# Feed-forward rework: four shared hidden banks, vector-engine sign summation before one transpose pass, spike offset folded into the attention residual, and reordered squares, contraction and attention layer norm

A Trainium2 kernel in raw Bass, reviewed for correctness before it was run.

## The reference

~~~python
import numpy as np
import jax
import jax.numpy as jnp
def _softmax(x, axis=-1):
    return jax.nn.softmax(x, axis=axis)
def _gelu(x):
    return jax.nn.gelu(x, approximate=True)
def _silu(x):
    return jax.nn.silu(x)
def _sigmoid(x):
    return jax.nn.sigmoid(x)
def _layernorm(x, axis=-1, eps=1e-05):
    m = jnp.mean(x, axis=axis, keepdims=True)
    v = jnp.var(x, axis=axis, keepdims=True)
    return (x - m) / jnp.sqrt(v + eps)
def _scatter_add(tgt, idx, src, axis=0):
    return tgt.at[idx].add(src)
def _segment_sum(src, seg, n):
    return jax.ops.segment_sum(src, seg, n)
kernel_name = 'mk_macaron_d1_jaxref_r8_8792a2'
def setup_inputs(seed: int=0):
    np.random.seed(seed)
    _w = jnp.asarray
    def _L0_attn_setup():
        import jax, jax.numpy as jnp
        import numpy as np
        D = 128
        B = 4
        S = 512
        LN_EPS = 1e-05
        def _layer_norm(x, gamma, beta):
            mu = jnp.mean(x, axis=-1, keepdims=True)
            var = jnp.mean(jnp.square(x - mu), axis=-1, keepdims=True)
            return (x - mu) * jax.lax.rsqrt(var + LN_EPS) * gamma + beta
        key = jax.random.key(seed)
        ks = jax.random.split(key, 5)
        scale = 1.0 / np.sqrt(D)
        return {'hidden_states': jax.random.normal(ks[0], (B, S, D), dtype=jnp.float32), 'attention_mask': jnp.ones((B, S), dtype=jnp.int32), 'Wk': jax.random.normal(ks[1], (D, D), dtype=jnp.float32) * scale, 'bk': jnp.zeros((D,), dtype=jnp.float32), 'Wka': jax.random.normal(ks[2], (D, D), dtype=jnp.float32) * scale, 'bka': jnp.zeros((D,), dtype=jnp.float32), 'Wv': jax.random.normal(ks[3], (D, D), dtype=jnp.float32) * scale, 'bv': jnp.zeros((D,), dtype=jnp.float32), 'gamma': jnp.ones((D,), dtype=jnp.float32), 'beta': jnp.zeros((D,), dtype=jnp.float32)}
    _L0_attn_in = _L0_attn_setup()
    def _L0_ffn_setup():
        import jax, jax.numpy as jnp
        import numpy as np
        import math
        BETA = 0.9
        THRESHOLD = 1.0
        NUM_STEPS = 5
        ALPHA = 2.0
        @jax.custom_vjp
        def spike_fn(u):
            return (u > 0).astype(u.dtype)
        def _spike_fwd(u):
            return (spike_fn(u), u)
        def _spike_bwd(u, g):
            s = jnp.pi / 2.0 * ALPHA * u
            return (g * (ALPHA / 2.0) / (1.0 + s * s),)
        spike_fn.defvjp(_spike_fwd, _spike_bwd)
        key = jax.random.key(seed)
        k1, k2, k3 = jax.random.split(key, 3)
        n_embd = 128
        x = jax.random.normal(k1, (4, 256, n_embd), dtype=jnp.float32)
        W_fc = jax.random.normal(k2, (4 * n_embd, n_embd), dtype=jnp.float32) / math.sqrt(n_embd)
        W_proj = jax.random.normal(k3, (n_embd, 4 * n_embd), dtype=jnp.float32) / math.sqrt(4 * n_embd)
        return {'x': x, 'W_fc': W_fc, 'W_proj': W_proj}
    _L0_ffn_in = _L0_ffn_setup()
    _d = {'L0_attn_hidden_states': _L0_attn_in['hidden_states'], 'L0_attn_attention_mask': _L0_attn_in['attention_mask'], 'L0_attn_Wk': _L0_attn_in['Wk'], 'L0_attn_bk': _L0_attn_in['bk'], 'L0_attn_Wka': _L0_attn_in['Wka'], 'L0_attn_bka': _L0_attn_in['bka'], 'L0_attn_Wv': _L0_attn_in['Wv'], 'L0_attn_bv': _L0_attn_in['bv'], 'L0_attn_gamma': _L0_attn_in['gamma'], 'L0_attn_beta': _L0_attn_in['beta'], 'L0_ffn_W_fc': _L0_ffn_in['W_fc'], 'L0_ffn_W_proj': _L0_ffn_in['W_proj']}
    _x0 = _d['L0_attn_hidden_states']
    _d['L0_attn_hidden_states'] = jax.random.normal(jax.random.fold_in(jax.random.key(seed), 1), (8, 512, 128), dtype=_x0.dtype)
    del _x0
    return _d
def reference(L0_attn_hidden_states, L0_attn_attention_mask, L0_attn_Wk, L0_attn_bk, L0_attn_Wka, L0_attn_bka, L0_attn_Wv, L0_attn_bv, L0_attn_gamma, L0_attn_beta, L0_ffn_W_fc, L0_ffn_W_proj):
    def _L0_attn_ref(hidden_states, attention_mask, Wk, bk, Wka, bka, Wv, bv, gamma, beta):
        import jax, jax.numpy as jnp
        import numpy as np
        D = 128
        B = 4
        S = 512
        LN_EPS = 1e-05
        def _layer_norm(x, gamma, beta):
            mu = jnp.mean(x, axis=-1, keepdims=True)
            var = jnp.mean(jnp.square(x - mu), axis=-1, keepdims=True)
            return (x - mu) * jax.lax.rsqrt(var + LN_EPS) * gamma + beta
        h = _layer_norm(hidden_states, gamma, beta)
        d_model = h.shape[-1]
        keys = jnp.einsum('bsd,ed->bse', h, Wk) + bk
        values = jnp.einsum('bsd,ed->bse', h, Wv) + bv
        key_att = jnp.einsum('bsd,ed->bse', keys, Wka) + bka
        keys_weight = jnp.exp(key_att / jnp.sqrt(jnp.asarray(d_model, h.dtype)))
        keys_weight = keys_weight / jnp.cumsum(keys_weight, axis=1)
        pooled_keys = jnp.cumsum(keys_weight * keys, axis=1)
        return pooled_keys * values
    def _L0_ffn_ref(x, W_fc, W_proj):
        import jax, jax.numpy as jnp
        import numpy as np
        import math
        BETA = 0.9
        THRESHOLD = 1.0
        NUM_STEPS = 5
        ALPHA = 2.0
        @jax.custom_vjp
        def spike_fn(u):
            return (u > 0).astype(u.dtype)
        def _spike_fwd(u):
            return (spike_fn(u), u)
        def _spike_bwd(u, g):
            s = jnp.pi / 2.0 * ALPHA * u
            return (g * (ALPHA / 2.0) / (1.0 + s * s),)
        spike_fn.defvjp(_spike_fwd, _spike_bwd)
        h = jnp.square(jax.nn.relu(jnp.einsum('bsd,fd->bsf', x, W_fc)))
        y = jnp.einsum('bsf,df->bsd', h, W_proj)
        def step(mem, _):
            reset = jax.lax.stop_gradient(spike_fn(mem - THRESHOLD))
            mem_new = BETA * mem + y - reset * THRESHOLD
            spk = spike_fn(mem_new - THRESHOLD)
            return (mem_new, spk)
        mem0 = jnp.zeros_like(y)
        _, spks = jax.lax.scan(step, mem0, None, length=NUM_STEPS)
        return jnp.sum(spks, axis=0) / NUM_STEPS
    x = L0_attn_hidden_states
    x = x + 0.5 * _L0_ffn_ref(_layernorm(x, axis=-1), L0_ffn_W_fc, L0_ffn_W_proj)
    x = x + _L0_attn_ref(_layernorm(x, axis=-1), L0_attn_attention_mask, L0_attn_Wk, L0_attn_bk, L0_attn_Wka, L0_attn_bka, L0_attn_Wv, L0_attn_bv, L0_attn_gamma, L0_attn_beta)
    x = x + 0.5 * _L0_ffn_ref(_layernorm(x, axis=-1), L0_ffn_W_fc, L0_ffn_W_proj)
    return x
_drawn_inputs = setup_inputs
def setup_inputs(seed=0):
    import zlib
    import numpy as np
    out = dict(_drawn_inputs(seed))
    spreads = {'L0_attn_bk': (0.0, 0.1),
     'L0_attn_bka': (0.0, 0.1),
     'L0_attn_bv': (0.0, 0.1),
     'L0_attn_gamma': (1.0, 0.2),
     'L0_attn_beta': (0.0, 0.1)}
    factors = {}
    for name, (base, spread) in spreads.items():
        noise = np.random.default_rng([zlib.crc32(name.encode()), seed]).standard_normal(out[name].shape)
        drawn = base * np.exp(spread * noise) if base else spread * noise
        out[name] = jnp.asarray(drawn.astype(out[name].dtype))
    for name, factor in factors.items():
        out[name] = (out[name] * factor).astype(out[name].dtype)
    return out
~~~

## The kernel before

This version passed the check below.

~~~python
from contextlib import ExitStack
import numpy as np
import concourse.bass as bass
from concourse import mybir
P = 128
F32 = mybir.dt.float32
F32R = mybir.dt.float32r
BF16 = mybir.dt.bfloat16
ALU = mybir.AluOpType
ACT = mybir.ActivationFunctionType
LN_EPS = 1e-5
SPIKE_DECAY, SPIKE_THRESHOLD, SPIKE_STEPS = 0.9, 1.0, 5
FF_JOBS = [("first", b) for b in range(6)] + [("second", 0), ("first", 6), ("second", 1), ("first", 7)] + \
          [("second", b) for b in range(2, 8)]
ATT_STEP = [3, 4, 5, 6, 7, 8, 10, 12]
POOL_SQUARES = (0, 1)
class FeedForward:
    def __init__(self, i):
        self.layer, self.batch = FF_JOBS[i]
        self.lane, self.turn = i % 2, i // 2
def feed_forward(i):
    return [FeedForward(i)] if 0 <= i < len(FF_JOBS) else []
def attention(i):
    return [ATT_STEP.index(i)] if i in ATT_STEP else []
def spike_count(y):
    one = np.float32(SPIKE_THRESHOLD)
    mem, count = np.float32(0), 0
    for _ in range(SPIKE_STEPS):
        reset = np.float32(mem - one > 0)
        mem = np.float32(np.float32(np.float32(SPIKE_DECAY) * mem) + y) - reset * one
        count += int(mem - one > 0)
    return count
def spike_levels():
    levels = []
    for k in range(1, SPIKE_STEPS + 1):
        low, high = (int(np.float32(v).view(np.uint32)) for v in (0.1, 2.0))
        while high - low > 1:
            mid = (low + high) // 2
            if spike_count(np.uint32(mid).view(np.float32)) >= k:
                high = mid
            else:
                low = mid
        levels.append(np.uint32(low).view(np.float32))
    return levels
def sign_form(level):
    ulp = 2.0 ** (int(np.floor(np.log2(level))) - 23)
    middle2 = 2 * int(float(level) / ulp) + 1
    for k in range(1, 4096):
        scale = 2**23 + k
        product = scale * middle2
        bias = float(np.float32(product * ulp * 2.0**-24))
        off = abs(int(bias / ulp * 2.0**24) - product)
        if off < 2**21:
            return scale * 2.0**-23, -bias
    raise ValueError("no scale separates the two")
def macaron_kernel(nc, x, wk, bk, wka, bka, wv, bv, gamma, beta, w_fc, w_proj, out):
    NB, S, D = x.shape
    NT = S // P
    FF = w_fc.shape[0]
    NC = FF // P
    HALF = S // 2
    assert D == P and S == 512 and FF == 512
    assert sorted(FF_JOBS) == sorted((l, b) for l in ("first", "second") for b in range(NB))
    for b in range(NB):
        assert FF_JOBS.index(("first", b)) + 3 <= ATT_STEP[b] <= FF_JOBS.index(("second", b)) - 3
    KEY_SCALE = float(1.0 / np.sqrt(np.float32(D)))
    LEVELS = [sign_form(level) for level in spike_levels()]
    NL = len(LEVELS)
    RESIDUAL_STEP = 0.5 / SPIKE_STEPS
    ACT_SQUARES = [c for c in range(NC) if c not in POOL_SQUARES]
    STEPS = len(FF_JOBS) + 1
    FF_AFFINE, ATT_AFFINE = (1.0, LN_EPS), (1.0 + LN_EPS, LN_EPS * LN_EPS)
    with ExitStack() as ctx:
        def sb(name, shape, dtype=F32):
            return ctx.enter_context(nc.sbuf_tensor(name, shape, dtype))
        def sem(name):
            return ctx.enter_context(nc.semaphore(name))
        def bank(name):
            return ctx.enter_context(nc.psum_tensor(name, [P, 512], F32))
        LANES = (0, 1)
        KINDS = (0, 1, "att")
        hidden = [[bank(f"hidden{l}_{k}") for k in range(2)] for l in LANES]
        work = [bank(f"work{l}") for l in LANES]
        att_work, att_value = bank("att_work"), bank("att_value")
        ident = sb("ident", [P, P])
        ident16 = sb("ident16", [P, P], BF16)
        ones = sb("ones", [P, S])
        ones16 = sb("ones16", [P, S], BF16)
        offset16 = sb("offset16", [P, P], BF16)
        minus_half = sb("minus_half", [P, NT])
        fc_raw = sb("fc_raw", [P, NC, P])
        proj_raw = sb("proj_raw", [P, NC, P])
        att_raw = sb("att_raw", [P, 3, P])
        vectors = sb("vectors", [P, 5])
        fc_hi = sb("fc_hi", [P, NC, P], F32R)
        fc_lo = sb("fc_lo", [P, NC, P], F32R)
        proj_t = sb("proj_t", [P, NC, P])
        att_t = sb("att_t", [P, 3, P])
        kv_full = sb("kv_full", [P, 2, P])
        kv_hi = sb("kv_hi", [P, 2, P], F32R)
        kv_lo = sb("kv_lo", [P, 2, P], F32R)
        kv_bias = sb("kv_bias", [P, 2])
        key_bias = sb("key_bias", [P, 1])
        x_of = {k: [sb(f"x_{k}_{b}", [P, NT, P]) for b in range(NB)] for k in ("first", "att", "second", "out")}
        NEXT = {"first": "att", "second": "out"}
        stats = {k: sb(f"stats_{k}", [P, NT, 6]) for k in KINDS}
        moments = {k: sb(f"moments_{k}", [P, NT, 2]) for k in KINDS}
        neg_mean = {k: sb(f"neg_mean_{k}", [P, NT]) for k in KINDS}
        var_eps = {k: sb(f"var_eps_{k}", [P, NT]) for k in KINDS}
        rstd = {k: sb(f"rstd_{k}", [P, NT]) for k in KINDS}
        normed = {k: sb(f"normed_{k}", [P, NT, P]) for k in KINDS}
        in_hi = [sb(f"in_hi{l}", [P, S], F32R) for l in LANES]
        in_lo = [sb(f"in_lo{l}", [P, S], F32R) for l in LANES]
        relu = [sb(f"relu{l}", [P, NC, S]) for l in LANES]
        square = [sb(f"square{l}", [P, NC, S]) for l in LANES]
        signs = [sb(f"signs{l}", [P, NL, S], BF16) for l in LANES]
        att_hi = [sb(f"att_hi{k}", [P, S], F32R) for k in range(2)]
        att_lo = [sb(f"att_lo{k}", [P, S], F32R) for k in range(2)]
        key = [sb(f"key{k}", [P, S]) for k in range(2)]
        weight = [sb(f"weight{k}", [P, S]) for k in range(2)]
        weight_sum = [sb(f"weight_sum{k}", [P, S]) for k in range(2)]
        inv_sum = sb("inv_sum", [P, S])
        share = sb("share", [P, S])
        share_key = sb("share_key", [P, S])
        pooled = sb("pooled", [P, S])
        attended = sb("attended", [P, S])
        zeros_made, ident_made, ident16_made = sem("zeros_made"), sem("ident_made"), sem("ident16_made")
        consts_made = sem("consts_made")
        x_loaded = [sem(f"x_loaded{b}") for b in range(NB)]
        fc_loaded, proj_loaded, att_loaded = sem("fc_loaded"), sem("proj_loaded"), sem("att_loaded")
        vectors_loaded = sem("vectors_loaded")
        fc_turned, proj_turned, att_turned, beta_mm = (sem(n) for n in ("fc_turned", "proj_turned", "att_turned", "beta_mm"))
        fc_hi_made, fc_ready, proj_ready = sem("fc_hi_made"), sem("fc_ready"), sem("proj_ready")
        att_copied, kv_full_made = sem("att_copied"), sem("kv_full_made")
        kv_hi_made, kv_ready, bias_ready = sem("kv_hi_made"), sem("kv_ready"), sem("bias_ready")
        out_stored = sem("out_stored")
        def sems(name, kinds):
            return {k: sem(f"{name}_{k}") for k in kinds}
        stats_made, moments_made = sems("stats_made", KINDS), sems("moments_made", KINDS)
        ln_args_made, rstd_made = sems("ln_args_made", KINDS), sems("rstd_made", KINDS)
        normed_made = sems("normed_made", KINDS)
        turned, hi_made, lo_made = sems("turned", KINDS), sems("hi_made", KINDS), sems("lo_made", KINDS)
        hidden_made, relu_made = sems("hidden_made", LANES), sems("relu_made", LANES)
        squares_act, squares_pool = sems("squares_act", LANES), sems("squares_pool", LANES)
        y_made, count_made = sems("y_made", LANES), sems("count_made", LANES)
        signs_made = sems("signs_made", LANES)
        x_made = sems("x_made", ("att", "second", "out"))
        key_mm, value_mm, key_made, att_mm = sem("key_mm"), sem("value_mm"), sem("key_made"), sem("att_mm")
        weight_made, sum_made, inv_made = sem("weight_made"), sem("sum_made"), sem("inv_made")
        share_made, share_key_made = sem("share_made"), sem("share_key_made")
        pooled_made, attended_made, attended_turned = sem("pooled_made"), sem("attended_made"), sem("attended_turned")
        def flat(tile):
            return tile[:].rearrange("p t d -> p (t d)")
        x_tiles = x.rearrange("b (t p) d -> b p t d", p=P)
        out_tiles = out.rearrange("b (t p) d -> b p t d", p=P)
        block = ctx.enter_context(nc.Block())
        @block.sync
        def _(sp):
            sp.dma_start(x_of["first"][0][:], x_tiles[0]).then_inc(x_loaded[0], 16)
            sp.dma_start(fc_raw[:], w_fc.rearrange("(c p) d -> p c d", p=P)).then_inc(fc_loaded, 16)
            sp.dma_start(x_of["first"][1][:], x_tiles[1]).then_inc(x_loaded[1], 16)
            sp.dma_start(proj_raw[:], w_proj.rearrange("d (c f) -> d c f", f=P)).then_inc(proj_loaded, 16)
            for b in range(2, NB):
                sp.dma_start(x_of["first"][b][:], x_tiles[b]).then_inc(x_loaded[b], 16)
            for b in range(NB):
                sp.wait_ge(x_made["out"], b + 1)
                sp.dma_start(out_tiles[b], x_of["out"][b][:]).then_inc(out_stored, 16)
            sp.wait_ge(out_stored, 16 * NB)
        @block.gpsimd
        def _(pool):
            nc.gpsimd.memset(ident[:], 0.0).then_inc(zeros_made, 1)
            nc.gpsimd.memset(minus_half[:], -0.5).then_inc(zeros_made, 1)
            pool.wait_ge(zeros_made, 2)
            nc.gpsimd.affine_select(out=ident[:], in_=ident[:], compare_op=ALU.not_equal, fill=1.0,
                                    base=0, pattern=[[-1, P]], channel_multiplier=1).then_inc(ident_made, 1)
            def normalise(kind, turn, source):
                pool.wait_ge(ln_args_made[kind], 2 * (turn + 1))
                nc.gpsimd.tensor_tensor(rstd[kind][:], var_eps[kind][:], minus_half[:], ALU.pow).then_inc(rstd_made[kind], 1)
                pool.wait_ge(rstd_made[kind], turn + 1)
                if turn:
                    pool.wait_ge(turned[kind], turn)
                for t in range(NT):
                    nc.gpsimd.tensor_scalar(normed[kind][:, t, :], source[:, t, :], neg_mean[kind][:, t:t + 1],
                                            rstd[kind][:, t:t + 1], ALU.add, ALU.mult).then_inc(normed_made[kind], 1)
            def ff_normalise(j):
                normalise(j.lane, j.turn, x_of[j.layer][j.batch])
            def att_normalise(b):
                normalise("att", b, x_of["att"][b])
            def ff_squares(j):
                for c in POOL_SQUARES:
                    pool.wait_ge(relu_made[j.lane], NC * j.turn + c + 1)
                    nc.gpsimd.tensor_tensor(square[j.lane][:, c, :], relu[j.lane][:, c, :], relu[j.lane][:, c, :],
                                            ALU.mult).then_inc(squares_pool[j.lane], 1)
            def att_shares(b, half):
                cols = slice(half * HALF, (half + 1) * HALF)
                pool.wait_ge(inv_made, 2 * b + half + 1)
                nc.gpsimd.tensor_tensor(share[:, cols], weight[b % 2][:, cols], inv_sum[:, cols], ALU.mult).then_inc(share_made, 1)
                pool.wait_ge(share_made, 2 * b + half + 1)
                nc.gpsimd.tensor_tensor(share_key[:, cols], share[:, cols], key[b % 2][:, cols],
                                        ALU.mult).then_inc(share_key_made, 1)
            ff_normalise(FeedForward(0))
            for i in range(STEPS):
                for b in attention(i - 1):
                    att_shares(b, 0)
                for j in feed_forward(i + 1):
                    ff_normalise(j)
                for b in attention(i - 1):
                    att_shares(b, 1)
                for j in feed_forward(i):
                    ff_squares(j)
                for b in attention(i + 1):
                    att_normalise(b)
        @block.scalar
        def _(act):
            for k, w in enumerate((wk, wv, wka)):
                act.dma_start(att_raw[:, k, :], w).then_inc(att_loaded, 16)
            for k, v in enumerate((bk, bv, bka, gamma, beta)):
                act.dma_start(vectors[:, k:k + 1], v.rearrange("(p a) -> p a", a=1)).then_inc(vectors_loaded, 16)
            def ff_hi(j):
                act.wait_ge(turned[j.lane], j.turn + 1)
                nc.scalar.activation(in_hi[j.lane][:], work[j.lane][:], ACT.Copy).then_inc(hi_made[j.lane], 1)
            def ff_relu(j, c):
                act.wait_ge(hidden_made[j.lane], NC * j.turn + c + 1)
                nc.scalar.activation(relu[j.lane][:, c, :], hidden[j.lane][c % 2][:], ACT.Relu).then_inc(relu_made[j.lane], 1)
            def ff_squares(j):
                for c in ACT_SQUARES:
                    act.wait_ge(relu_made[j.lane], NC * j.turn + c + 1)
                    nc.scalar.activation(square[j.lane][:, c, :], relu[j.lane][:, c, :],
                                         ACT.Square).then_inc(squares_act[j.lane], 1)
            def ff_sign(j, k):
                if k == 0:
                    act.wait_ge(y_made[j.lane], j.turn + 1)
                scale, bias = LEVELS[k]
                nc.scalar.activation(signs[j.lane][:, k, :], work[j.lane][:], ACT.Sign, bias=bias,
                                     scale=scale).then_inc(signs_made[j.lane], 1)
            def att_part_hi(b):
                act.wait_ge(turned["att"], b + 1)
                nc.scalar.activation(att_hi[b % 2][:], att_work[:], ACT.Copy).then_inc(hi_made["att"], 1)
            def att_key(b):
                act.wait_ge(key_mm, b + 1)
                if b == 0:
                    act.wait_ge(bias_ready, 2)
                nc.scalar.activation(key[b % 2][:], att_work[:], ACT.Identity, bias=kv_bias[:, 0:1]).then_inc(key_made, 1)
            def att_weight(b):
                act.wait_ge(att_mm, b + 1)
                nc.scalar.activation(weight[b % 2][:], att_work[:], ACT.Exp, bias=key_bias[:, 0:1],
                                     scale=KEY_SCALE).then_inc(weight_made, 1)
            act.wait_ge(fc_turned, 1)
            nc.scalar.activation(flat(fc_hi), hidden[1][0][:], ACT.Copy).then_inc(fc_hi_made, 1)
            for i in range(STEPS):
                for j in feed_forward(i):
                    ff_hi(j)
                if i == 0:
                    act.wait_ge(proj_turned, 1)
                    nc.scalar.activation(flat(proj_t), hidden[1][1][:], ACT.Copy).then_inc(proj_ready, 1)
                for b in attention(i):
                    att_part_hi(b)
                for j in feed_forward(i - 1):
                    ff_sign(j, 0)
                for b in attention(i):
                    att_key(b)
                for c in range(NC):
                    for j in feed_forward(i - 1):
                        ff_sign(j, c + 1)
                    for j in feed_forward(i):
                        ff_relu(j, c)
                for b in attention(i):
                    att_weight(b)
                for j in feed_forward(i):
                    ff_squares(j)
        @block.vector
        def _(dve):
            def layer_norm(kind, turn, source, affine):
                for t in range(NT):
                    nc.vector.bn_stats(stats[kind][:, t, :], source[:, t, :]).then_inc(stats_made[kind], 1)
                for t in range(NT):
                    dve.wait_ge(stats_made[kind], NT * turn + t + 1)
                    nc.vector.bn_aggr(moments[kind][:, t, :], stats[kind][:, t, :]).then_inc(moments_made[kind], 1)
                if turn:
                    dve.wait_ge(normed_made[kind], NT * turn)
                dve.wait_ge(moments_made[kind], NT * (turn + 1))
                nc.vector.tensor_scalar(var_eps[kind][:], moments[kind][:, :, 1], *affine, ALU.mult,
                                        ALU.add).then_inc(ln_args_made[kind], 1)
                nc.vector.tensor_scalar(neg_mean[kind][:], moments[kind][:, :, 0], -1.0, None,
                                        ALU.mult).then_inc(ln_args_made[kind], 1)
            def ff_layer_norm(j):
                if j.layer == "first":
                    dve.wait_ge(x_loaded[j.batch], 16)
                else:
                    dve.wait_ge(x_made["second"], j.batch + 1)
                layer_norm(j.lane, j.turn, x_of[j.layer][j.batch], FF_AFFINE)
            def att_layer_norm(b):
                dve.wait_ge(x_made["att"], b + 1)
                layer_norm("att", b, x_of["att"][b], ATT_AFFINE)
            def ff_lo(j):
                dve.wait_ge(hi_made[j.lane], j.turn + 1)
                nc.vector.tensor_tensor(in_lo[j.lane][:], work[j.lane][:], in_hi[j.lane][:].bitcast(F32),
                                        ALU.subtract).then_inc(lo_made[j.lane], 1)
            def att_part_lo(b):
                dve.wait_ge(hi_made["att"], b + 1)
                nc.vector.tensor_tensor(att_lo[b % 2][:], att_work[:], att_hi[b % 2][:].bitcast(F32),
                                        ALU.subtract).then_inc(lo_made["att"], 1)
            def ff_add(j):
                dve.wait_ge(count_made[j.lane], j.turn + 1)
                nc.vector.scalar_tensor_tensor(
                    flat(x_of[NEXT[j.layer]][j.batch]), work[j.lane][:], RESIDUAL_STEP / 2,
                    flat(x_of[j.layer][j.batch]), ALU.mult, ALU.add).then_inc(x_made[NEXT[j.layer]], 1)
            def att_sum(b):
                dve.wait_ge(weight_made, b + 1)
                nc.vector.tensor_tensor_scan(weight_sum[b % 2][:], ones[:], weight[b % 2][:], 0.0,
                                             ALU.mult, ALU.add).then_inc(sum_made, 1)
            def att_invert(b, half):
                cols = slice(half * HALF, (half + 1) * HALF)
                dve.wait_ge(sum_made, b + 1)
                if b and half == 0:
                    dve.wait_ge(share_made, 2 * b)
                nc.vector.reciprocal(inv_sum[:, cols], weight_sum[b % 2][:, cols]).then_inc(inv_made, 1)
            def att_pool(b):
                dve.wait_ge(share_key_made, 2 * (b + 1))
                nc.vector.tensor_tensor_scan(pooled[:], ones[:], share_key[:], 0.0, ALU.mult, ALU.add).then_inc(pooled_made, 1)
                dve.wait_ge(pooled_made, b + 1)
                dve.wait_ge(value_mm, b + 1)
                nc.vector.scalar_tensor_tensor(attended[:], att_value[:], kv_bias[:, 1:2], pooled[:],
                                               ALU.add, ALU.mult).then_inc(attended_made, 1)
            def att_add(b):
                dve.wait_ge(attended_turned, b + 1)
                nc.vector.tensor_tensor(flat(x_of["second"][b]), att_value[:], flat(x_of["att"][b]),
                                        ALU.add).then_inc(x_made["second"], 1)
            nc.vector.memset(ones[:], 1.0).then_inc(consts_made, 1)
            nc.vector.memset(ones16[:], 1.0).then_inc(consts_made, 1)
            nc.vector.memset(offset16[:], NL / P).then_inc(consts_made, 1)
            ff_layer_norm(FeedForward(0))
            dve.wait_ge(ident_made, 1)
            nc.vector.tensor_copy(ident16[:], ident[:]).then_inc(ident16_made, 1)
            dve.wait_ge(fc_hi_made, 1)
            nc.vector.tensor_tensor(flat(fc_lo), hidden[1][0][:], flat(fc_hi).bitcast(F32), ALU.subtract).then_inc(fc_ready, 1)
            def attention_weights():
                dve.wait_ge(att_turned, 1)
                nc.vector.tensor_copy(flat(att_t), att_work[:, 0:3 * P]).then_inc(att_copied, 1)
                dve.wait_ge(att_copied, 1)
                dve.wait_ge(vectors_loaded, 16 * 5)
                nc.vector.tensor_scalar(kv_full[:], att_t[:, 0:2, :], vectors[:, 3:4], None, ALU.mult).then_inc(kv_full_made, 1)
                dve.wait_ge(kv_full_made, 1)
                nc.vector.tensor_copy(kv_hi[:], kv_full[:]).then_inc(kv_hi_made, 1)
                dve.wait_ge(kv_hi_made, 1)
                nc.vector.tensor_tensor(kv_lo[:], kv_full[:], kv_hi[:].bitcast(F32), ALU.subtract).then_inc(kv_ready, 1)
            def attention_biases():
                dve.wait_ge(beta_mm, 1)
                nc.vector.tensor_tensor(kv_bias[:], att_value[:, 0:2], vectors[:, 0:2], ALU.add).then_inc(bias_ready, 1)
                nc.vector.tensor_scalar(key_bias[:], vectors[:, 2:3], KEY_SCALE, None, ALU.mult).then_inc(bias_ready, 1)
            for i in range(STEPS):
                for b in attention(i - 1):
                    att_invert(b, 0)
                for j in feed_forward(i):
                    ff_lo(j)
                for b in attention(i):
                    att_part_lo(b)
                for b in attention(i - 2):
                    att_add(b)
                for j in feed_forward(i + 1):
                    ff_layer_norm(j)
                if i == 0:
                    attention_weights()
                if i == 1:
                    attention_biases()
                for b in attention(i - 1):
                    att_invert(b, 1)
                for b in attention(i + 1):
                    att_layer_norm(b)
                for b in attention(i - 1):
                    att_pool(b)
                for b in attention(i):
                    att_sum(b)
                for j in feed_forward(i - 1):
                    ff_add(j)
        @block.tensor
        def _(pe):
            def product(dst, w_hi, w_lo, x_hi, x_lo):
                nc.tensor.matmul(dst, w_lo, x_hi, start=True, stop=False)
                nc.tensor.matmul(dst, w_hi, x_lo, start=False, stop=False)
                return nc.tensor.matmul(dst, w_hi, x_hi, start=False, stop=True)
            def ff_turn(j):
                if j.turn:
                    last = FeedForward(FF_JOBS.index((j.layer, j.batch)) - 2)
                    pe.wait_ge(x_made[NEXT[last.layer]], last.batch + 1)
                for t in range(NT):
                    pe.wait_ge(normed_made[j.lane], NT * j.turn + t + 1)
                    last = nc.tensor.transpose(work[j.lane][:, t * P:(t + 1) * P], normed[j.lane][:, t, :], ident[:])
                last.then_inc(turned[j.lane], 1)
            def ff_expand(j, c):
                if c == 0:
                    pe.wait_ge(lo_made[j.lane], j.turn + 1)
                if NC * j.turn + c >= 2:
                    pe.wait_ge(relu_made[j.lane], NC * j.turn + c - 1)
                product(hidden[j.lane][c % 2][:], fc_hi[:, c, :], fc_lo[:, c, :], in_hi[j.lane][:],
                        in_lo[j.lane][:]).then_inc(hidden_made[j.lane], 1)
            def ff_contract(j, c):
                if c in ACT_SQUARES:
                    pe.wait_ge(squares_act[j.lane], len(ACT_SQUARES) * j.turn + ACT_SQUARES.index(c) + 1)
                else:
                    pe.wait_ge(squares_pool[j.lane], len(POOL_SQUARES) * j.turn + POOL_SQUARES.index(c) + 1)
                mm = nc.tensor.matmul(work[j.lane][:], proj_t[:, c, :], square[j.lane][:, c, :],
                                      start=(c == 0), stop=(c == NC - 1))
                if c == NC - 1:
                    mm.then_inc(y_made[j.lane], 1)
            def ff_count(j):
                pe.wait_ge(signs_made[j.lane], NL * (j.turn + 1))
                nc.tensor.matmul(work[j.lane][:], offset16[:], ones16[:], start=True, stop=False, skip_group_check=True)
                for t in range(NT):
                    for k in range(NL):
                        last = nc.tensor.matmul(work[j.lane][:, t * P:(t + 1) * P], signs[j.lane][:, k, t * P:(t + 1) * P],
                                                ident16[:], start=False, stop=(k == NL - 1), skip_group_check=True)
                last.then_inc(count_made[j.lane], 1)
            def att_turn(b):
                if b:
                    pe.wait_ge(weight_made, b)
                for t in range(NT):
                    pe.wait_ge(normed_made["att"], NT * b + t + 1)
                    last = nc.tensor.transpose(att_work[:, t * P:(t + 1) * P], normed["att"][:, t, :], ident[:])
                last.then_inc(turned["att"], 1)
            def att_keys(b):
                pe.wait_ge(lo_made["att"], b + 1)
                product(att_work[:], kv_hi[:, 0, :], kv_lo[:, 0, :], att_hi[b % 2][:], att_lo[b % 2][:]).then_inc(key_mm, 1)
            def att_values(b):
                if b:
                    pe.wait_ge(x_made["second"], b)
                product(att_value[:], kv_hi[:, 1, :], kv_lo[:, 1, :], att_hi[b % 2][:], att_lo[b % 2][:]).then_inc(value_mm, 1)
            def att_key_attention(b):
                pe.wait_ge(key_made, b + 1)
                nc.tensor.matmul(att_work[:], att_t[:, 2, :], key[b % 2][:], start=True, stop=True).then_inc(att_mm, 1)
            def att_turn_back(b):
                pe.wait_ge(attended_made, b + 1)
                for t in range(NT):
                    last = nc.tensor.transpose(att_value[:, t * P:(t + 1) * P], attended[:, t * P:(t + 1) * P], ident[:])
                last.then_inc(attended_turned, 1)
            pe.wait_ge(ident_made, 1)
            pe.wait_ge(fc_loaded, 16)
            for c in range(NC):
                last = nc.tensor.transpose(hidden[1][0][:, c * P:(c + 1) * P], fc_raw[:, c, :], ident[:])
            last.then_inc(fc_turned, 1)
            for i in range(STEPS):
                for j in feed_forward(i - 1):
                    if i == 1:
                        pe.wait_ge(proj_ready, 1)
                    ff_contract(j, 0)
                    ff_contract(j, 1)
                for j in feed_forward(i):
                    ff_turn(j)
                for b in attention(i):
                    att_turn(b)
                for b in attention(i - 2):
                    att_turn_back(b)
                for j in feed_forward(i - 1):
                    ff_contract(j, 2)
                    ff_contract(j, 3)
                if i == 0:
                    pe.wait_ge(proj_loaded, 16)
                    for c in range(NC):
                        last = nc.tensor.transpose(hidden[1][1][:, c * P:(c + 1) * P], proj_raw[:, c, :], ident[:])
                    last.then_inc(proj_turned, 1)
                    pe.wait_ge(fc_ready, 1)
                for b in attention(i):
                    att_keys(b)
                for j in feed_forward(i):
                    for c in range(NC):
                        ff_expand(j, c)
                if i == 0:
                    pe.wait_ge(att_loaded, 16 * 3)
                    for a in range(3):
                        last = nc.tensor.transpose(att_work[:, a * P:(a + 1) * P], att_raw[:, a, :], ident[:])
                    last.then_inc(att_turned, 1)
                if i == 1:
                    pe.wait_ge(att_copied, 1)
                    pe.wait_ge(vectors_loaded, 16 * 5)
                    for a in range(2):
                        last = nc.tensor.matmul(att_value[:, a:a + 1], att_t[:, a, :], vectors[:, 4:5], start=True, stop=True)
                    last.then_inc(beta_mm, 1)
                    pe.wait_ge(kv_ready, 1)
                    pe.wait_ge(ident16_made, 1)
                    pe.wait_ge(consts_made, 3)
                    pe.wait_ge(bias_ready, 2)
                for b in attention(i):
                    att_key_attention(b)
                for b in attention(i - 1):
                    att_values(b)
                for j in feed_forward(i - 1):
                    ff_count(j)
_INS = ["L0_attn_hidden_states", "L0_attn_Wk", "L0_attn_bk", "L0_attn_Wka", "L0_attn_bka", "L0_attn_Wv",
        "L0_attn_bv", "L0_attn_gamma", "L0_attn_beta", "L0_ffn_W_fc", "L0_ffn_W_proj"]
def kernel(**inputs):
    import numpy as _np
    import concourse.bacc as _bacc
    from concourse import mybir as _mybir
    from concourse.bass_utils import run_bass_kernel_spmd as _run
    nc = _bacc.Bacc("TRN2", target_bir_lowering=False, num_devices=1)
    arrays, args = {}, []
    for name in _INS:
        a = _np.ascontiguousarray(inputs[name])
        arrays[f"in_{name}_dram"] = a
        args.append(nc.dram_tensor(f"in_{name}_dram", a.shape, _mybir.dt.from_np(a.dtype), kind="ExternalInput").ap())
    shape = inputs["L0_attn_hidden_states"].shape
    out = nc.dram_tensor("out_0_dram", shape, _mybir.dt.float32, kind="ExternalOutput").ap()
    macaron_kernel(nc, *args, out)
    r = _run(nc, [arrays], core_ids=[0])
    return r.results[0]["out_0_dram"]
~~~

## The change

The change takes work off TensorE and GpSimd in the macaron kernel. The five sign planes of a job are added on VectorE in bf16, so the count needs four matmuls in place of twenty-one. The constant half of the spike count leaves both feed-forward adds and returns once, as `2 * OFFSET`, in the attention residual, because layer norm ignores a constant shift. The four hidden PSUM banks are shared by both lanes, one bank per chunk. GpSimd keeps only chunk 0's square, which is contracted last, and attention layer norm is issued earlier.

~~~diff
--- before.py
+++ after.py
@@ -12,9 +12,10 @@
 SPIKE_DECAY, SPIKE_THRESHOLD, SPIKE_STEPS = 0.9, 1.0, 5
 FF_JOBS = [("first", b) for b in range(6)] + [("second", 0), ("first", 6), ("second", 1), ("first", 7)] + \
           [("second", b) for b in range(2, 8)]
 ATT_STEP = [3, 4, 5, 6, 7, 8, 10, 12]
-POOL_SQUARES = (0, 1)
+POOL_SQUARES = (0,)
+CONTRACT_ORDER = (1, 2, 3, 0)
 class FeedForward:
     def __init__(self, i):
         self.layer, self.batch = FF_JOBS[i]
         self.lane, self.turn = i % 2, i // 2
@@ -66,8 +67,9 @@
     KEY_SCALE = float(1.0 / np.sqrt(np.float32(D)))
     LEVELS = [sign_form(level) for level in spike_levels()]
     NL = len(LEVELS)
     RESIDUAL_STEP = 0.5 / SPIKE_STEPS
+    OFFSET = NL * RESIDUAL_STEP / 2
     ACT_SQUARES = [c for c in range(NC) if c not in POOL_SQUARES]
     STEPS = len(FF_JOBS) + 1
     FF_AFFINE, ATT_AFFINE = (1.0, LN_EPS), (1.0 + LN_EPS, LN_EPS * LN_EPS)
     with ExitStack() as ctx:
@@ -78,16 +80,14 @@
         def bank(name):
             return ctx.enter_context(nc.psum_tensor(name, [P, 512], F32))
         LANES = (0, 1)
         KINDS = (0, 1, "att")
-        hidden = [[bank(f"hidden{l}_{k}") for k in range(2)] for l in LANES]
+        hidden = [bank(f"hidden{c}") for c in range(NC)]
         work = [bank(f"work{l}") for l in LANES]
         att_work, att_value = bank("att_work"), bank("att_value")
         ident = sb("ident", [P, P])
         ident16 = sb("ident16", [P, P], BF16)
         ones = sb("ones", [P, S])
-        ones16 = sb("ones16", [P, S], BF16)
-        offset16 = sb("offset16", [P, P], BF16)
         minus_half = sb("minus_half", [P, NT])
         fc_raw = sb("fc_raw", [P, NC, P])
         proj_raw = sb("proj_raw", [P, NC, P])
         att_raw = sb("att_raw", [P, 3, P])
@@ -113,8 +113,11 @@
         in_lo = [sb(f"in_lo{l}", [P, S], F32R) for l in LANES]
         relu = [sb(f"relu{l}", [P, NC, S]) for l in LANES]
         square = [sb(f"square{l}", [P, NC, S]) for l in LANES]
         signs = [sb(f"signs{l}", [P, NL, S], BF16) for l in LANES]
+        sign_pairs = sb("sign_pairs", [P, 2, S], BF16)
+        sign_four = sb("sign_four", [P, S], BF16)
+        sign_sum = [sb(f"sign_sum{l}", [P, S], BF16) for l in LANES]
         att_hi = [sb(f"att_hi{k}", [P, S], F32R) for k in range(2)]
         att_lo = [sb(f"att_lo{k}", [P, S], F32R) for k in range(2)]
         key = [sb(f"key{k}", [P, S]) for k in range(2)]
         weight = [sb(f"weight{k}", [P, S]) for k in range(2)]
@@ -143,8 +146,10 @@
         hidden_made, relu_made = sems("hidden_made", LANES), sems("relu_made", LANES)
         squares_act, squares_pool = sems("squares_act", LANES), sems("squares_pool", LANES)
         y_made, count_made = sems("y_made", LANES), sems("count_made", LANES)
         signs_made = sems("signs_made", LANES)
+        sign_pairs_made, sign_four_made = sem("sign_pairs_made"), sem("sign_four_made")
+        sign_sum_made = sems("sign_sum_made", LANES)
         x_made = sems("x_made", ("att", "second", "out"))
         key_mm, value_mm, key_made, att_mm = sem("key_mm"), sem("value_mm"), sem("key_made"), sem("att_mm")
         weight_made, sum_made, inv_made = sem("weight_made"), sem("sum_made"), sem("inv_made")
         share_made, share_key_made = sem("share_made"), sem("share_key_made")
@@ -203,14 +208,14 @@
                 for b in attention(i - 1):
                     att_shares(b, 0)
                 for j in feed_forward(i + 1):
                     ff_normalise(j)
+                for b in attention(i + 1):
+                    att_normalise(b)
                 for b in attention(i - 1):
                     att_shares(b, 1)
                 for j in feed_forward(i):
                     ff_squares(j)
-                for b in attention(i + 1):
-                    att_normalise(b)
         @block.scalar
         def _(act):
             for k, w in enumerate((wk, wv, wka)):
                 act.dma_start(att_raw[:, k, :], w).then_inc(att_loaded, 16)
@@ -220,17 +225,19 @@
                 act.wait_ge(turned[j.lane], j.turn + 1)
                 nc.scalar.activation(in_hi[j.lane][:], work[j.lane][:], ACT.Copy).then_inc(hi_made[j.lane], 1)
             def ff_relu(j, c):
                 act.wait_ge(hidden_made[j.lane], NC * j.turn + c + 1)
-                nc.scalar.activation(relu[j.lane][:, c, :], hidden[j.lane][c % 2][:], ACT.Relu).then_inc(relu_made[j.lane], 1)
+                nc.scalar.activation(relu[j.lane][:, c, :], hidden[c][:], ACT.Relu).then_inc(relu_made[j.lane], 1)
             def ff_squares(j):
                 for c in ACT_SQUARES:
                     act.wait_ge(relu_made[j.lane], NC * j.turn + c + 1)
                     nc.scalar.activation(square[j.lane][:, c, :], relu[j.lane][:, c, :],
                                          ACT.Square).then_inc(squares_act[j.lane], 1)
             def ff_sign(j, k):
                 if k == 0:
                     act.wait_ge(y_made[j.lane], j.turn + 1)
+                if k == 0 and j.turn:
+                    act.wait_ge(sign_sum_made[j.lane], j.turn)
                 scale, bias = LEVELS[k]
                 nc.scalar.activation(signs[j.lane][:, k, :], work[j.lane][:], ACT.Sign, bias=bias,
                                      scale=scale).then_inc(signs_made[j.lane], 1)
             def att_part_hi(b):
@@ -245,15 +252,15 @@
                 act.wait_ge(att_mm, b + 1)
                 nc.scalar.activation(weight[b % 2][:], att_work[:], ACT.Exp, bias=key_bias[:, 0:1],
                                      scale=KEY_SCALE).then_inc(weight_made, 1)
             act.wait_ge(fc_turned, 1)
-            nc.scalar.activation(flat(fc_hi), hidden[1][0][:], ACT.Copy).then_inc(fc_hi_made, 1)
+            nc.scalar.activation(flat(fc_hi), hidden[2][:], ACT.Copy).then_inc(fc_hi_made, 1)
             for i in range(STEPS):
                 for j in feed_forward(i):
                     ff_hi(j)
                 if i == 0:
                     act.wait_ge(proj_turned, 1)
-                    nc.scalar.activation(flat(proj_t), hidden[1][1][:], ACT.Copy).then_inc(proj_ready, 1)
+                    nc.scalar.activation(flat(proj_t), att_value[:], ACT.Copy).then_inc(proj_ready, 1)
                 for b in attention(i):
                     att_part_hi(b)
                 for j in feed_forward(i - 1):
                     ff_sign(j, 0)
@@ -299,8 +306,21 @@
             def att_part_lo(b):
                 dve.wait_ge(hi_made["att"], b + 1)
                 nc.vector.tensor_tensor(att_lo[b % 2][:], att_work[:], att_hi[b % 2][:].bitcast(F32),
                                         ALU.subtract).then_inc(lo_made["att"], 1)
+            def ff_sum_signs(j):
+                made, job = signs[j.lane], 2 * j.turn + j.lane
+                dve.wait_ge(signs_made[j.lane], NL * j.turn + 4)
+                if job:
+                    dve.wait_ge(sign_four_made, job)
+                nc.vector.tensor_tensor(sign_pairs[:], made[:, 0:2, :], made[:, 2:4, :], ALU.add).then_inc(sign_pairs_made, 1)
+                dve.wait_ge(sign_pairs_made, job + 1)
+                nc.vector.tensor_tensor(sign_four[:], sign_pairs[:, 0, :], sign_pairs[:, 1, :],
+                                        ALU.add).then_inc(sign_four_made, 1)
+                dve.wait_ge(sign_four_made, job + 1)
+                dve.wait_ge(signs_made[j.lane], NL * (j.turn + 1))
+                nc.vector.tensor_tensor(sign_sum[j.lane][:], sign_four[:], made[:, 4, :],
+                                        ALU.add).then_inc(sign_sum_made[j.lane], 1)
             def ff_add(j):
                 dve.wait_ge(count_made[j.lane], j.turn + 1)
                 nc.vector.scalar_tensor_tensor(
                     flat(x_of[NEXT[j.layer]][j.batch]), work[j.lane][:], RESIDUAL_STEP / 2,
@@ -323,18 +343,16 @@
                 nc.vector.scalar_tensor_tensor(attended[:], att_value[:], kv_bias[:, 1:2], pooled[:],
                                                ALU.add, ALU.mult).then_inc(attended_made, 1)
             def att_add(b):
                 dve.wait_ge(attended_turned, b + 1)
-                nc.vector.tensor_tensor(flat(x_of["second"][b]), att_value[:], flat(x_of["att"][b]),
-                                        ALU.add).then_inc(x_made["second"], 1)
+                nc.vector.scalar_tensor_tensor(flat(x_of["second"][b]), att_value[:], 2 * OFFSET, flat(x_of["att"][b]),
+                                               ALU.add, ALU.add).then_inc(x_made["second"], 1)
             nc.vector.memset(ones[:], 1.0).then_inc(consts_made, 1)
-            nc.vector.memset(ones16[:], 1.0).then_inc(consts_made, 1)
-            nc.vector.memset(offset16[:], NL / P).then_inc(consts_made, 1)
             ff_layer_norm(FeedForward(0))
             dve.wait_ge(ident_made, 1)
             nc.vector.tensor_copy(ident16[:], ident[:]).then_inc(ident16_made, 1)
             dve.wait_ge(fc_hi_made, 1)
-            nc.vector.tensor_tensor(flat(fc_lo), hidden[1][0][:], flat(fc_hi).bitcast(F32), ALU.subtract).then_inc(fc_ready, 1)
+            nc.vector.tensor_tensor(flat(fc_lo), hidden[2][:], flat(fc_hi).bitcast(F32), ALU.subtract).then_inc(fc_ready, 1)
             def attention_weights():
                 dve.wait_ge(att_turned, 1)
                 nc.vector.tensor_copy(flat(att_t), att_work[:, 0:3 * P]).then_inc(att_copied, 1)
                 dve.wait_ge(att_copied, 1)
@@ -358,18 +376,20 @@
                 for b in attention(i - 2):
                     att_add(b)
                 for j in feed_forward(i + 1):
                     ff_layer_norm(j)
+                for b in attention(i + 1):
+                    att_layer_norm(b)
                 if i == 0:
                     attention_weights()
                 if i == 1:
                     attention_biases()
                 for b in attention(i - 1):
                     att_invert(b, 1)
-                for b in attention(i + 1):
-                    att_layer_norm(b)
                 for b in attention(i - 1):
                     att_pool(b)
+                for j in feed_forward(i - 1):
+                    ff_sum_signs(j)
                 for b in attention(i):
                     att_sum(b)
                 for j in feed_forward(i - 1):
                     ff_add(j)
@@ -389,28 +409,26 @@
                 last.then_inc(turned[j.lane], 1)
             def ff_expand(j, c):
                 if c == 0:
                     pe.wait_ge(lo_made[j.lane], j.turn + 1)
-                if NC * j.turn + c >= 2:
-                    pe.wait_ge(relu_made[j.lane], NC * j.turn + c - 1)
-                product(hidden[j.lane][c % 2][:], fc_hi[:, c, :], fc_lo[:, c, :], in_hi[j.lane][:],
+                for last in feed_forward(FF_JOBS.index((j.layer, j.batch)) - 1):
+                    pe.wait_ge(relu_made[last.lane], NC * last.turn + c + 1)
+                product(hidden[c][:], fc_hi[:, c, :], fc_lo[:, c, :], in_hi[j.lane][:],
                         in_lo[j.lane][:]).then_inc(hidden_made[j.lane], 1)
             def ff_contract(j, c):
                 if c in ACT_SQUARES:
                     pe.wait_ge(squares_act[j.lane], len(ACT_SQUARES) * j.turn + ACT_SQUARES.index(c) + 1)
                 else:
                     pe.wait_ge(squares_pool[j.lane], len(POOL_SQUARES) * j.turn + POOL_SQUARES.index(c) + 1)
                 mm = nc.tensor.matmul(work[j.lane][:], proj_t[:, c, :], square[j.lane][:, c, :],
-                                      start=(c == 0), stop=(c == NC - 1))
-                if c == NC - 1:
+                                      start=(c == CONTRACT_ORDER[0]), stop=(c == CONTRACT_ORDER[-1]))
+                if c == CONTRACT_ORDER[-1]:
                     mm.then_inc(y_made[j.lane], 1)
             def ff_count(j):
-                pe.wait_ge(signs_made[j.lane], NL * (j.turn + 1))
-                nc.tensor.matmul(work[j.lane][:], offset16[:], ones16[:], start=True, stop=False, skip_group_check=True)
-                for t in range(NT):
-                    for k in range(NL):
-                        last = nc.tensor.matmul(work[j.lane][:, t * P:(t + 1) * P], signs[j.lane][:, k, t * P:(t + 1) * P],
-                                                ident16[:], start=False, stop=(k == NL - 1), skip_group_check=True)
+                pe.wait_ge(sign_sum_made[j.lane], j.turn + 1)
+                for t in range(NT):
+                    last = nc.tensor.matmul(work[j.lane][:, t * P:(t + 1) * P], sign_sum[j.lane][:, t * P:(t + 1) * P],
+                                            ident16[:], start=True, stop=True)
                 last.then_inc(count_made[j.lane], 1)
             def att_turn(b):
                 if b:
                     pe.wait_ge(weight_made, b)
@@ -435,29 +453,29 @@
                 last.then_inc(attended_turned, 1)
             pe.wait_ge(ident_made, 1)
             pe.wait_ge(fc_loaded, 16)
             for c in range(NC):
-                last = nc.tensor.transpose(hidden[1][0][:, c * P:(c + 1) * P], fc_raw[:, c, :], ident[:])
+                last = nc.tensor.transpose(hidden[2][:, c * P:(c + 1) * P], fc_raw[:, c, :], ident[:])
             last.then_inc(fc_turned, 1)
             for i in range(STEPS):
                 for j in feed_forward(i - 1):
                     if i == 1:
                         pe.wait_ge(proj_ready, 1)
-                    ff_contract(j, 0)
-                    ff_contract(j, 1)
+                    for c in CONTRACT_ORDER[:2]:
+                        ff_contract(j, c)
                 for j in feed_forward(i):
                     ff_turn(j)
                 for b in attention(i):
                     att_turn(b)
                 for b in attention(i - 2):
                     att_turn_back(b)
                 for j in feed_forward(i - 1):
-                    ff_contract(j, 2)
-                    ff_contract(j, 3)
+                    for c in CONTRACT_ORDER[2:]:
+                        ff_contract(j, c)
                 if i == 0:
                     pe.wait_ge(proj_loaded, 16)
                     for c in range(NC):
-                        last = nc.tensor.transpose(hidden[1][1][:, c * P:(c + 1) * P], proj_raw[:, c, :], ident[:])
+                        last = nc.tensor.transpose(att_value[:, c * P:(c + 1) * P], proj_raw[:, c, :], ident[:])
                     last.then_inc(proj_turned, 1)
                     pe.wait_ge(fc_ready, 1)
                 for b in attention(i):
                     att_keys(b)
@@ -476,9 +494,8 @@
                         last = nc.tensor.matmul(att_value[:, a:a + 1], att_t[:, a, :], vectors[:, 4:5], start=True, stop=True)
                     last.then_inc(beta_mm, 1)
                     pe.wait_ge(kv_ready, 1)
                     pe.wait_ge(ident16_made, 1)
-                    pe.wait_ge(consts_made, 3)
                     pe.wait_ge(bias_ready, 2)
                 for b in attention(i):
                     att_key_attention(b)
                 for b in attention(i - 1):
~~~

## The check

The check is the build for the chip, then a run in the instruction-level simulator with its race detector on. The run must end, and the outputs must be finite and agree with the reference within bounds. The ways it can end:

A. it passes
B. a data race: two accesses to the same memory (SBUF, PSUM or DRAM) that nothing orders, a PSUM bank conflict among them
C. a semaphore race: a wait that different increments can meet, or an increment or clear that is not ordered with a wait and can change what the wait sees
D. deadlock or hang: instructions wait on each other for ever, whether the build finds the cycle, the simulator stops, or the run times out
E. NaN or inf turns up in an output or on the way
F. wrong values: finite, but they differ from the reference by more than the check allows
G. a read of memory that was never written or still holds another tile's data, or an access out of bounds
H. the build refuses the kernel: no space, an operand or instruction that the hardware rules do not allow, or a check of the builder such as low-precision accumulation
I. the chip stops the program with an error

## The review, before the run

**PSUM banks.** Four `hidden`, two `work` and two attention banks make eight.
- `hidden[c]` is now shared by consecutive jobs. `ff_expand` waits for `relu_made[last.lane]` at `NC * last.turn + c + 1`, which is the previous job's read of that same bank. Job 0 gets an empty list from `feed_forward(-1)`.
- The `w_fc` transposes use `hidden[2]`. ScalarE reads it, then VectorE after `fc_hi_made`. TensorE waits for `fc_ready` before the first expand.
- The `w_proj` transposes use `att_value`. ScalarE's copy raises `proj_ready`, which TensorE awaits at the top of step 1, before the beta matmul writes that bank.

**Contraction.** The order 1, 2, 3, 0 opens the group at chunk 1, closes it at chunk 0 and raises `y_made` there. The transposes in between go to the other lane's bank or the attention banks. Counts are `3 * turn + 1..3` for `squares_act` and `turn + 1` for `squares_pool`, matching `ACT_SQUARES = [1, 2, 3]` and one pool chunk.

**Sign sums.**
- `job = 2 * turn + lane` is the job index, and calls run 0..15, so both shared semaphores count correctly.
- The first add needs four signs (`NL * j.turn + 4`) and the last add needs all five. ScalarE writes plane 4 while VectorE reads planes 0..3, which are disjoint bytes.
- ScalarE overwrites `signs` only after `sign_sum_made[j.lane] >= j.turn`.
- `sign_pairs` is guarded by `sign_four_made >= job`.
- `sign_four` has no direct guard against the earlier `sign_sum` read. The chain `sign_sum_made`, `ff_count`, `count_made`, `ff_add(job-1)` closes it before the next `ff_sum_signs`.
- `sign_sum[lane]` is reused after the `ff_add` of two jobs earlier, so TensorE's read is over.
- `ff_count` overwrites `work` only after `sign_sum_made`, which implies that all five ScalarE reads finished.
- Its four start/stop matmuls use disjoint columns and never accumulate. The Trainium skill's PSUM page says a start clears status bits and not data, so the earlier columns survive.

**Deadlock.** For step i:
- VectorE runs `ff_lo(i)` before anything that needs `hidden_made(i)`. `ff_sum_signs(i-1)` needs ScalarE signs interleaved with `ff_relu(i)`, and those need that `ff_lo` and the previous job's relus.
- `ff_count(i-1)` follows `att_values(i-1)`, whose `x_made["second"]` wait is met by `att_add(i-2)` early in the same step.
- GpSimd's earlier `att_normalise(i+1)` waits for `att_turn(i)`. That needs only step i-1 work and the opening of TensorE's step.
- The moved `att_layer_norm(i+1)` needs `x_made["att"]` from step i-1 or earlier, by the `+ 3` assert. `att_part_lo(i)` still precedes it and orders reuse of `moments`.

No cycle appears, and step 16 drains job 15.

**Numerics.** `OFFSET` is 5 × 0.1 / 2 = 0.25. `x_att` is 0.25 low, adding 0.5 makes `x_second` 0.25 high, and the last `0.05 * sum` then gives the exact algebra. Both layer norms remove the shift. Sums of five ±1 values are exact in bf16. The new rounding and contraction order could flip a spike lying on a threshold, worth 0.1 in one element, but the earlier version carried comparable fp32 noise.

**Space and operands.** SBUF grows by about 4 KiB to about 176 KiB per partition, against about 208 usable. `att_add` has one PSUM tensor input. No reference to `ones16` or `offset16` remains.

**Least trusted place.** Removing `pe.wait_ge(consts_made, 3)` leaves no wait on `consts_made`. `ones` is written by a VectorE memset and read by `att_sum` and `att_pool` on VectorE. The Trainium skill's VectorE: DVE Perf Modes page warns that a back-to-back read after write is unsafe, but says an intervening op or a semaphore removes the hazard. Here many VectorE ops follow the memset, and VectorE waits on their increments, starting with `stats_made`. The engine is strict FIFO, so a later op's completion covers the memset. The kernel already relies on this form on TensorE, where only the last transpose carries `turned`.

Chances: A 0.86, B 0.05, C 0.01, D 0.02, E 0.005, F 0.035, G 0.005, H 0.01, I 0.005.

Forecast: A

## The result

The version passed the check.

## Which parts matter

Each of these was run through the same check:

- the change without its part at lines 224 to 255 (from `nc.scalar.activation(relu[j.lane][:, c, :], hidden[j.lane][c % 2][:], `) of the kernel before: was refused by the build ("AssertionError: activation partition size mismatch: AP[0] has 128 partitions, AP[1] has 512 partitions /   line 518, in kernel: macaron_kernel(nc, *args, out) /   line 218, in macaron_kernel: @block.scalar")

## Why

The run passed with the race detector on, so the orderings below held in the simulator. The counts are taken from the code.

**Shared hidden banks.** `hidden[c]` now serves every job, so the wait names the previous job and not the lane. `pe.wait_ge(relu_made[last.lane], NC * last.turn + c + 1)` is met when ScalarE has finished reading that chunk's bank for job i-1. Job 0 has no predecessor, because `feed_forward(-1)` returns an empty list. The same order is also implied by `lo_made`: on ScalarE, `ff_squares` of job i-1 waits for all four of that job's relus before `ff_hi` of job i raises `hi_made`, and `ff_lo` follows that.

**Contraction order.** `start=(c == CONTRACT_ORDER[0])` opens the group at chunk 1. The stop flag and `y_made` move to chunk 0. Had `start=(c == 0)` stayed, on a chip the last matmul would have dropped the sums of chunks 1 to 3. Had `y_made` stayed at chunk 3, ScalarE could have read `work` before the last matmul (neither run).

**Sign sums.** `job = 2 * turn + lane` runs 0 to 15, which matches the shared counters. `sign_four` has no direct guard, but `ff_add(job-1)` stands earlier on VectorE. It waits on `count_made`, which follows `sign_sum_made`, the last read of `sign_four`. `ff_count` may overwrite `work` because `sign_sum_made` comes after all five sign reads.

The new `act.wait_ge(sign_sum_made[j.lane], j.turn)` is already implied. `y_made` follows `ff_turn`, which waits for the `ff_add` two jobs back.

**GpSimd order.** `att_normalise` for step i+1 now precedes `att_shares(b, 1)` for step i-1. It waits on `ln_args_made["att"]`, so `att_layer_norm` must stay ahead of `att_pool` on VectorE, and it does.

With `att_layer_norm` placed after `att_pool`, step 4 would stop. On VectorE, `att_pool(0)` comes first and waits for `share_key_made` to reach 2. On GpSimd, `att_normalise(2)` comes first and waits for that layer norm. The second half, `att_shares(0, 1)`, is stuck behind it (not run).

**Attention statistics.** `bn_aggr` overwrites `moments` before `layer_norm` waits on `normed_made`. The earlier reads are covered in consecutive attention steps because `att_part_lo(b)` of the same step comes before the layer norm, and its `hi_made` follows the previous normalisation.

**The constant.** `OFFSET` is 5 × 0.1 / 2 = 0.25. The attention input is 0.25 low. Adding `2 * OFFSET` leaves `x_second` 0.25 high, and the final `0.05 * sum` lands on the reference. Layer norm ignores both shifts. Integers from -5 to 5 are exact in bf16.

**`consts_made`.** It is still incremented but no longer waited on. Before, TensorE waited for 3 and VectorE later waited on TensorE's counts. Now the memset of `ones` and its readers share VectorE only. Many ops lie between, with waits on later increments such as `stats_made`.

**What the runs do not settle.** The one partial run was refused by the build. It left `hidden[1][0][:]`, which the scalar block reaches first, and `hidden[j.lane][c % 2][:]` indexing into a single bank, hence "AP[0] has 128 partitions, AP[1] has 512 partitions". It shows that the index rewrite is needed and says nothing about the waits, including the sign wait in the same part. The passing run also does not show which rule let the detector accept `ones`, or how close any spike came to its threshold.

## On a chip

The simulator pass leaves open the `ones` read after write with no direct semaphore. The Trainium skill's VectorE: DVE Perf Modes page reports stale reads on trn2 between consecutive VectorE ops and says one intervening op removes them; many ops intervene here, so by that page and the code it should hold. Whether rounding on the chip moves a spike across a threshold is shown by nothing above.

## The review in hindsight

The forecast was right. What decided it was following the two places without a direct guard to their end: `sign_four`, through "The chain `sign_sum_made`, `ff_count`, `count_made`, `ff_add(job-1)`", and `ones`, through the many VectorE ops and awaited increments after the memset. The offset algebra with 0.25 and 0.5 closed the values.

There is one real gap in the deadlock part. It says that the earlier `att_normalise(i+1)` waits for `att_turn(i)`. That call also waits on `ln_args_made`, and the second half of `att_shares` now stands behind it. So the new GpSimd order makes it essential that `att_layer_norm` precedes `att_pool` on VectorE. The review checked what the layer norm needs, but not that it stands ahead of `att_pool`. The two loop bodies read side by side show that it does.

The review also did not say that the removed `consts_made` wait had earlier given `ones` a semaphore path through TensorE.

## What to carry to other kernels

When banks indexed per lane become shared by all jobs, rewrite every index and make each reuse wait name the previous user of that bank; the partial run above shows the build refusing one stale index. When a constant is folded into a later residual, carry it through every stage with numbers. When a contraction is reordered, check that the start flag, the stop flag and the completion increment moved with it, since on a chip a matmul with start in mid-group overwrites the partial sums and raises no error.
